# A change to a kernel

A Trainium2 kernel in Tile for eight cores. Each change is traced through the code before it is run; then its result is given, and at the end why.

## The reference

~~~python
import numpy as np
import jax
import jax.numpy as jnp
def _softmax(x, axis=-1):
    return jax.nn.softmax(x, axis=axis)
def _gelu(x):
    return jax.nn.gelu(x, approximate=True)
def _silu(x):
    return jax.nn.silu(x)
def _sigmoid(x):
    return jax.nn.sigmoid(x)
def _layernorm(x, axis=-1, eps=1e-05):
    m = jnp.mean(x, axis=axis, keepdims=True)
    v = jnp.var(x, axis=axis, keepdims=True)
    return (x - m) / jnp.sqrt(v + eps)
def _scatter_add(tgt, idx, src, axis=0):
    return tgt.at[idx].add(src)
def _segment_sum(src, seg, n):
    return jax.ops.segment_sum(src, seg, n)
kernel_name = 'mk_seq_preln_d1_jaxref_r4_28f100'
def setup_float32(seed: int=0):
    np.random.seed(seed)
    _w = jnp.asarray
    def _L0_attn_setup():
        import jax, jax.numpy as jnp
        import numpy as np
        D = 512
        EPS = 1e-05
        def _hgrn_scan(a, b):
            def comb(c1, c2):
                a1, b1 = c1
                a2, b2 = c2
                return (a1 * a2, b1 * a2 + b2)
            _, h = jax.lax.associative_scan(comb, (a, b), axis=1)
            return h
        key = jax.random.key(0)
        ks = jax.random.split(key, 6)
        B, T = (4, 1024)
        gain = 2 ** (-2.5)
        scale = gain * np.sqrt(6.0 / (D + D))
        def w(k):
            return jax.random.uniform(k, (D, D), jnp.float32, -scale, scale)
        return {'hidden_states': jax.random.normal(ks[0], (B, T, D), jnp.float32), 'Wi': w(ks[1]), 'Wf': w(ks[2]), 'Wg': w(ks[3]), 'Wo': w(ks[4]), 'g_norm_weight': jnp.ones((D,), jnp.float32)}
    _L0_attn_in = _L0_attn_setup()
    def _L0_ffn_setup():
        import jax, jax.numpy as jnp
        import numpy as np
        B_, S_, H_, O_ = (4, 512, 512, 512)
        E_, R_ = (8, 16)
        LORA_ALPHA = 16.0
        key = jax.random.key(0)
        ks = jax.random.split(key, 5)
        x = jax.random.normal(ks[0], (B_, S_, H_), dtype=jnp.float32)
        W = jax.random.normal(ks[1], (O_, H_), dtype=jnp.float32) * 0.02
        gate_w = jax.random.normal(ks[2], (E_, H_), dtype=jnp.float32) * 0.02
        A = jax.random.normal(ks[3], (E_, R_, H_), dtype=jnp.float32) * 0.02
        B = jax.random.normal(ks[4], (E_, O_, R_), dtype=jnp.float32) * 0.02
        return {'x': x, 'W': W, 'gate_w': gate_w, 'A': A, 'B': B}
    _L0_ffn_in = _L0_ffn_setup()
    _d = {'L0_attn_hidden_states': _L0_attn_in['hidden_states'], 'L0_attn_Wi': _L0_attn_in['Wi'], 'L0_attn_Wf': _L0_attn_in['Wf'], 'L0_attn_Wg': _L0_attn_in['Wg'], 'L0_attn_Wo': _L0_attn_in['Wo'], 'L0_attn_g_norm_weight': _L0_attn_in['g_norm_weight'], 'L0_ffn_W': _L0_ffn_in['W'], 'L0_ffn_gate_w': _L0_ffn_in['gate_w'], 'L0_ffn_A': _L0_ffn_in['A'], 'L0_ffn_B': _L0_ffn_in['B']}
    _x0 = _d['L0_attn_hidden_states']
    _d['L0_attn_hidden_states'] = jax.random.normal(jax.random.fold_in(jax.random.key(0), 1), (2, 2048, 512), dtype=_x0.dtype)
    del _x0
    return _d
def reference_float32(L0_attn_hidden_states, L0_attn_Wi, L0_attn_Wf, L0_attn_Wg, L0_attn_Wo, L0_attn_g_norm_weight, L0_ffn_W, L0_ffn_gate_w, L0_ffn_A, L0_ffn_B):
    def _L0_attn_ref(hidden_states, Wi, Wf, Wg, Wo, g_norm_weight):
        import jax, jax.numpy as jnp
        import numpy as np
        D = 512
        EPS = 1e-05
        def _hgrn_scan(a, b):
            def comb(c1, c2):
                a1, b1 = c1
                a2, b2 = c2
                return (a1 * a2, b1 * a2 + b2)
            _, h = jax.lax.associative_scan(comb, (a, b), axis=1)
            return h
        x = hidden_states
        i_raw = jnp.einsum('btd,de->bte', x, Wi)
        f_raw = jnp.einsum('btd,de->bte', x, Wf)
        i = jax.nn.silu(i_raw) * jax.nn.sigmoid(-f_raw)
        a = jnp.exp(jax.nn.log_sigmoid(f_raw))
        o = _hgrn_scan(a, i)
        g = jnp.einsum('btd,de->bte', x, Wg)
        rms = o * jax.lax.rsqrt(jnp.mean(o * o, axis=-1, keepdims=True) + EPS)
        o = rms * g_norm_weight * (g * jax.nn.sigmoid(g))
        return jnp.einsum('btd,de->bte', o, Wo)
    def _L0_ffn_ref(x, W, gate_w, A, B):
        import jax, jax.numpy as jnp
        import numpy as np
        B_, S_, H_, O_ = (4, 512, 512, 512)
        E_, R_ = (8, 16)
        LORA_ALPHA = 16.0
        bsz, seq, hid = x.shape
        E = gate_w.shape[0]
        x_flat = x.reshape(-1, hid)
        out = x_flat @ W.T
        logits = x_flat @ gate_w.T
        probs = jax.nn.softmax(logits, axis=-1)
        topk_w, topk_idx = jax.lax.top_k(probs, 2)
        topk_w = topk_w / jnp.sum(topk_w, axis=-1, keepdims=True)
        onehot = jax.nn.one_hot(topk_idx, E, dtype=x.dtype)
        wmat = jnp.einsum('tk,tke->te', topk_w, onehot) * LORA_ALPHA
        h = jnp.einsum('th,erh->etr', x_flat, A)
        hw = h * wmat.T[:, :, None]
        lora = jnp.einsum('etr,eor->to', hw, B)
        return (out + lora).reshape(bsz, seq, -1)
    x = L0_attn_hidden_states
    x = x + _L0_attn_ref(_layernorm(x, axis=-1), L0_attn_Wi, L0_attn_Wf, L0_attn_Wg, L0_attn_Wo, L0_attn_g_norm_weight)
    x = x + _L0_ffn_ref(_layernorm(x, axis=-1), L0_ffn_W, L0_ffn_gate_w, L0_ffn_A, L0_ffn_B)
    return x
_drawn_inputs = setup_float32
def setup_float32(seed=0):
    import zlib
    import numpy as np
    out = dict(_drawn_inputs(seed))
    spreads = {'L0_attn_g_norm_weight': (1.0, 0.6)}
    factors = {'L0_attn_Wf': 4.79}
    for name, (base, spread) in spreads.items():
        noise = np.random.default_rng([zlib.crc32(name.encode()), seed]).standard_normal(out[name].shape)
        drawn = base * np.exp(spread * noise) if base else spread * noise
        out[name] = jnp.asarray(drawn.astype(out[name].dtype))
    for name, factor in factors.items():
        out[name] = (out[name] * factor).astype(out[name].dtype)
    return out
def setup_inputs():
    return {k: jnp.asarray(v).astype(jnp.bfloat16) for k, v in setup_float32(0).items()}
def reference(**inputs):
    out = reference_float32(**{k: v.astype(jnp.float32) for k, v in inputs.items()})
    return jax.tree.map(lambda v: v.astype(jnp.bfloat16), out)
~~~

## The kernel

This version passes the check below.

~~~python
import contextlib
import concourse.bass as bass
import concourse.tile as tile
from concourse import mybir
from concourse.libnrt import PhysicalAddress, get_dma_mask_from_physical, logical_to_physical_core_id
from concourse.kernels.custom_comms.operand import DstId, remote_transfer
from concourse.masks import make_identity
BF = mybir.dt.bfloat16
F32 = mybir.dt.float32
U32 = mybir.dt.uint32
ALU = mybir.AluOpType
ACT = mybir.ActivationFunctionType
AX = mybir.AxisListType
ENG = mybir.EngineType
NT = 4
EPS = 1e-5
NP = 2 * NT
def input_shard_spec():
    return {"L0_attn_hidden_states": (None, ("core_a", "core_b", "hbm"), None)}
def _peer(arm, rank):
    root = arm.logical - arm.logical % 8
    ph = logical_to_physical_core_id(root + rank, arm.node_id_4 & 1, trn_type="TRN2")
    pa = PhysicalAddress.from_phys(ph, node_id=arm.node_id_4)
    return pa, get_dma_mask_from_physical(arm.pa.phys, ph)
def kernel(tc, ins, outs):
    nc = tc.nc
    x = ins["L0_attn_hidden_states"]
    out = outs[0]
    ov = out.rearrange("b (c s p) d -> p b c s d", c=8, s=2, p=128)
    kview = lambda w: w.rearrange("(k p) e -> p k e", p=128)
    with (
        tc.tile_pool(name="sb", bufs=1) as sb,
        tc.tile_pool(name="pm", bufs=4, space=bass.MemoryType.PSUM) as pm,
        tc.tile_pool(name="pt", bufs=2, space=bass.MemoryType.PSUM) as pt,
        tc.tile_pool(name="pq", bufs=2, space=bass.MemoryType.PSUM) as pq,
        contextlib.ExitStack() as man,
    ):
        man.enter_context(tc.manual_schedule(engines={ENG.PE, ENG.Activation, ENG.DVE, ENG.Pool, ENG.SP}))
        xt = [sb.tile([128, 512], BF, name=f"xt{t}") for t in range(NT)]
        W = {n: sb.tile([128, 4, 512], BF, name=n) for n in ("wf", "wi", "wg", "wo")}
        gn = sb.tile([128, 4], BF, name="gn")
        bw = sb.tile([128, 8, 4, 16], BF, name="bw")
        wT = sb.tile([128, 4, 512], BF, name="wT")
        agT = sb.tile([128, 4, 144], BF, name="agT")
        aw = sb.tile([128, 512], BF, name="aw")
        epst = sb.tile([128, 1], F32, name="epst")
        nc.vector.memset(epst[:], EPS)
        dum = sb.tile([128, 2], F32, name="dum")
        xin = lambda t: x[t // 2, (t % 2) * 128:(t % 2) * 128 + 128, :]
        nc.sync.dma_start(out=xt[0][:], in_=xin(0))
        nc.scalar.dma_start(out=xt[1][:], in_=xin(1))
        nc.scalar.activation(dum[:, 0:1], epst[:], ACT.Silu)
        nc.sync.dma_start(out=xt[2][:], in_=xin(2))
        nc.scalar.dma_start(out=aw[:], in_=ins["L0_ffn_A"].rearrange("e r h -> (e r) h"))
        nc.sync.dma_start(out=xt[3][:], in_=xin(3))
        nc.sync.dma_start(out=W["wf"][:], in_=kview(ins["L0_attn_Wf"]))
        nc.sync.dma_start(out=W["wi"][:], in_=kview(ins["L0_attn_Wi"]))
        for k in range(4):
            nc.sync.dma_start_transpose(out=wT[:, k, :], in_=ins["L0_ffn_W"][:, k * 128:(k + 1) * 128])
        nc.sync.dma_start(out=W["wg"][:], in_=kview(ins["L0_attn_Wg"]))
        nc.sync.dma_start(out=W["wo"][:], in_=kview(ins["L0_attn_Wo"]))
        nc.sync.dma_start(out=gn[:], in_=ins["L0_attn_g_norm_weight"].rearrange("(k p) -> p k", p=128))
        nc.sync.dma_start(out=bw[:], in_=ins["L0_ffn_B"].rearrange("e (p j) r -> p e j r", j=4))
        for k in range(4):
            nc.sync.dma_start(out=agT[:, k, 136:144],
                              in_=ins["L0_ffn_gate_w"][:, k * 128:(k + 1) * 128].rearrange("e p -> p e"))
        zero = sb.tile([128, 512], BF, name="zero")
        nc.vector.memset(zero[:], 0.0)
        ident = sb.tile([128, 128], BF, name="ident")
        make_identity(nc, ident[:])
        ones = sb.tile([128, 1], BF, name="ones")
        nc.gpsimd.memset(ones[:], 1.0 / 2048.0)
        mhalf = sb.tile([128, 4], F32, name="mhalf")
        nc.gpsimd.memset(mhalf[:], -0.5)
        iota8 = sb.tile([128, 8], U32, name="iota8")
        nc.gpsimd.iota(iota8[:], [[1, 8]], base=0, channel_multiplier=0, allow_small_or_imprecise_dtypes=True)
        xs = [sb.tile([128, 8, 8], F32, name=f"xs{h}") for h in range(2)]
        for h in range(2):
            nc.gpsimd.memset(xs[h][:, 0, :], 0.0)
            nc.gpsimd.memset(xs[h][:, 1:8, 0:4], 1.0)
            nc.gpsimd.memset(xs[h][:, 1:8, 4:8], 0.0)
        recv = [sb.tile([128, 7, 256], BF, name=f"recv{n}") for n in range(NP)]
        warm = pm.tile([128, 512], F32, name="mm")
        for _ in range(9):
            nc.tensor.matmul(warm[:], zero[:, 0:128], zero[:], start=True, stop=True)
        st = {t: sb.tile([128, 6], F32, name=f"st{t}") for t in (0, 1)}
        mv = {t: sb.tile([128, 2], F32, name=f"mv{t}") for t in (0, 1)}
        ve = [sb.tile([128, 1], F32, name=f"ve{t}") for t in range(NT)]
        rs = [sb.tile([128, 1], F32, name=f"rs{t}") for t in range(NT)]
        xn = [sb.tile([128, 512], BF, name=f"xn{t}") for t in range(NT)]
        xnT = [sb.tile([128, 4, 256], BF, name=f"xnT{h}") for h in range(2)]
        junk = sb.tile([128, 512], BF, name="junk")
        sums = {t: sb.tile([128, 1], F32, name=f"sum{t}") for t in (2, 3)}
        ssq = {t: sb.tile([128, 1], F32, name=f"ssq{t}") for t in (2, 3)}
        nm = {t: sb.tile([128, 1], F32, name=f"nm{t}") for t in (2, 3)}
        V, S, P, T = nc.vector, nc.scalar, nc.gpsimd, nc.tensor
        EN = {"V": V, "S": S, "P": P}
        def cp(eng, dst, src):
            if eng == "S":
                S.copy(dst, src)
            else:
                EN[eng].tensor_copy(dst, src)
        def bn(t):
            V.bn_stats(st[t][:], xt[t][:])
            V.bn_aggr(mv[t][:], st[t][:])
        def asum(t):
            S.activation(junk[:], xt[t][:], ACT.Identity, accum_out=sums[t][:])
        def nmean(t):
            V.tensor_scalar(nm[t][:], sums[t][:], -1.0 / 512.0, None, ALU.mult)
        def assq(t):
            S.activation(junk[:], xt[t][:], ACT.Square, bias=nm[t][:], accum_out=ssq[t][:])
        def rstd(t):
            if t < 2:
                P.tensor_scalar(ve[t][:], mv[t][:, 1:2], 1.0, EPS, ALU.mult, ALU.add)
            else:
                P.tensor_scalar(ve[t][:], ssq[t][:], 1.0 / 512.0, EPS, ALU.mult, ALU.add)
            P.tensor_tensor(rs[t][:], ve[t][:], mhalf[:, 0:1], ALU.pow)
        def n(t):
            if t >= 2:
                V.tensor_scalar(xn[t][:], xt[t][:], nm[t][:], rs[t][:], ALU.add, ALU.mult)
            else:
                V.tensor_scalar(xn[t][:], xt[t][:], mv[t][:, 0:1], rs[t][:], ALU.subtract, ALU.mult)
        tbp = {}
        def tb(t):
            tbp[t] = (pt if t < 2 else pq).tile([128, 4, 128], BF, name="tp" if t < 2 else "hl")
            for k in range(4):
                T.transpose(tbp[t][:, k, :], xn[t][:, k * 128:(k + 1) * 128], ident[:])
        def tbv(t, eng="V"):
            cp(eng, xnT[t // 2][:, :, (t % 2) * 128:(t % 2) * 128 + 128], tbp[t][:])
        bn(0)
        rstd(0)
        bn(1)
        asum(2)
        asum(3)
        nmean(2)
        n(0)
        rstd(1)
        nmean(3)
        assq(2)
        assq(3)
        n(1)
        rstd(2)
        rstd(3)
        tb(0)
        tbv(0)
        tb(1)
        tbv(1)
        gnf = sb.tile([128, 4], F32, name="gnf")
        aa = sb.tile([128, 4, 512], F32, name="aa")
        na = sb.tile([128, 4, 512], BF, name="na")
        hh = sb.tile([128, 4, 512], F32, name="hh")
        bb_ = sb.tile([128, 4, 512], BF, name="bb")
        si = sb.tile([128, 4, 512], BF, name="si")
        sg = sb.tile([128, 4, 512], BF, name="sg")
        thf = sb.tile([128, 4, 512], F32, name="thf")
        st8 = [sb.tile([128, 8], F32, name=f"st8{h}") for h in range(2)]
        hin = [sb.tile([128, 4, 8], F32, name=f"hin{h}") for h in range(2)]
        q1 = [sb.tile([128, 4, 128], F32, name=f"q1{h}") for h in range(2)]
        q2 = [sb.tile([128, 4, 64], F32, name=f"q2{h}") for h in range(2)]
        wos = sb.tile([128, 4, 512], BF, name="wos")
        bw2 = sb.tile([128, 4, 8, 16], BF, name="bw2")
        wmu = sb.tile([128, 4], F32, name="wmu")
        wmc = sb.tile([128, 4], BF, name="wmc")
        xc = [sb.tile([128, 512], BF, name=f"xc{t}") for t in range(NT)]
        bT = sb.tile([128, 512], BF, name="bT")
        cch = {}
        if True:
            hsl = lambda H: slice(H * 256, H * 256 + 256)
            fi, gp, ab = {}, {}, {}
            def cc():
                cch[0] = man.enter_context(tc.collective(
                    replica_groups=[list(range(8))], shared_outs=[a[:] for a in xs + recv], sems=2 + NP))
            def gnf_():
                P.tensor_scalar(gnf[:], gn[:], -0.5, 0.0, ALU.mult, ALU.add)
            def wmn(k):
                S.activation(junk[:], W["wo"][:, k, :], ACT.Identity, scale=1.0 / 512.0, accum_out=wmu[:, k:k + 1])
            def wmc_():
                P.tensor_tensor(wmc[:], wmu[:], gnf[:], ALU.mult)
            def wos_(k):
                P.tensor_scalar(wos[:, k, :], W["wo"][:, k, :], wmu[:, k:k + 1], gnf[:, k:k + 1], ALU.subtract, ALU.mult)
            def xc_(t, eng):
                if t < 2:
                    args = (mv[t][:, 0:1], None, ALU.subtract) if eng == "V" else (mv[t][:, 0:1], 0.0, ALU.subtract, ALU.add)
                else:
                    args = (nm[t][:], None, ALU.add) if eng == "V" else (nm[t][:], 0.0, ALU.add, ALU.add)
                EN[eng].tensor_scalar(xc[t][:], xt[t][:], *args)
            def agm():
                ab[0] = pt.tile([128, 4, 128], BF, name="tp")
                for k in range(4):
                    T.transpose(ab[0][:, k, 0:128], aw[:, k * 128:(k + 1) * 128], ident[:])
            def agv(eng):
                cp(eng, agT[:, :, 0:128], ab[0][:])
            def bc():
                P.tensor_copy(bw2[:].rearrange("p j e r -> p e j r"), bw[:])
            def bmm():
                ab[1] = pt.tile([128, 4, 128], BF, name="tp")
                for k in range(4):
                    T.transpose(ab[1][:, k, :], bw2[:, k].rearrange("p e r -> p (e r)"), ident[:])
            def btv(eng):
                dst = bT[:].rearrange("q (p j) -> q j p", j=4)
                if eng == "S":
                    S.activation(dst, ab[1][:], ACT.Copy, scale=-8.0)
                else:
                    V.tensor_scalar(dst, ab[1][:], -8.0, None, ALU.mult)
            def gh():
                P.tensor_scalar(agT[:, :, 128:136], agT[:, :, 136:144], 0.5, 0.0, ALU.mult, ALU.add)
            def pair(w, q, H):
                ps = pm.tile([128, 2, 256], F32, name="mm")
                for i in range(2):
                    e = 2 * q + i
                    for k in range(4):
                        T.matmul(ps[:, i, :], w[:, k, e * 128:(e + 1) * 128], xnT[H][:, k, :], start=k == 0, stop=k == 3)
                return ps
            def fh(q, h):
                if h == 0:
                    fi["f", q, 0] = pm.tile([128, 2, 256], F32, name="mm")
                c = slice(h * 128, h * 128 + 128)
                for i in range(2):
                    e = 2 * q + i
                    for k in range(4):
                        T.matmul(fi["f", q, 0][:, i, c], W["wf"][:, k, e * 128:(e + 1) * 128], xnT[0][:, k, c],
                                 start=k == 0, stop=k == 3)
            def fm(q, H):
                fi["f", q, H] = pair(W["wf"], q, H)
            def im(q, H):
                fi["i", q, H] = pair(W["wi"], q, H)
            def gm(q, H):
                gp[q, H] = pair(W["wg"], q, H)
            def gs(q, H):
                S.activation(sg[:, 2 * q:2 * q + 2, hsl(H)], gp[q, H][:], ACT.Silu)
            def ft(q, H):
                S.activation(thf[:, 2 * q:2 * q + 2, hsl(H)], fi["f", q, H][:], ACT.Tanh, scale=0.5)
            def fa(e, H, eng):
                if eng == "S":
                    S.activation(aa[:, e, hsl(H)], thf[:, e, hsl(H)], ACT.Copy, scale=0.5, bias=0.5)
                else:
                    EN[eng].tensor_scalar(aa[:, e, hsl(H)], thf[:, e, hsl(H)], 0.5, 0.5, ALU.mult, ALU.add)
            def sl(e, H):
                S.activation(si[:, e, hsl(H)], fi["i", e // 2, H][:, e % 2, :], ACT.Silu)
            def bb(e, H, eng):
                d, a, b = bb_[:, e, hsl(H)], thf[:, e, hsl(H)], si[:, e, hsl(H)]
                if eng == "V":
                    V.scalar_tensor_tensor(d, a, -1.0, b, ALU.add, ALU.mult)
                else:
                    P.tensor_scalar(na[:, e, hsl(H)], a, 1.0, -1.0, ALU.mult, ALU.add)
                    P.tensor_tensor(d, na[:, e, hsl(H)], b, ALU.mult)
            def hs(e, H):
                V.tensor_tensor_scan(hh[:, e, hsl(H)], aa[:, e, hsl(H)], bb_[:, e, hsl(H)], 0.0, ALU.mult, ALU.add)
            def qa(e, H, eng):
                o_ = H * 256
                EN[eng].tensor_tensor(q1[H][:, e, :], aa[:, e, o_:o_ + 128], aa[:, e, o_ + 128:o_ + 256], ALU.mult)
            def qb(e, H, eng):
                EN[eng].tensor_tensor(q2[H][:, e, :], q1[H][:, e, 0:64], q1[H][:, e, 64:128], ALU.mult)
            def qr(H, lo, hi):
                V.tensor_reduce(st8[H][:, lo:hi], q2[H][:, lo:hi, :], axis=AX.X, op=ALU.mult)
            def st_(H):
                V.tensor_copy(st8[H][:, 4:8].unsqueeze(2), hh[:, :, H * 256 + 255:H * 256 + 256])
            def ex(H):
                cc_ = cch[0]
                for arm in tc.SwitchCoreId([ENG.Pool]):
                    rank = arm.logical % 8
                    if rank < 7:
                        tr_, used = [], 0
                        for d in range(7, rank, -1):
                            pa, reach = _peer(arm, d)
                            m = 0
                            for free in (reach & ~used, reach):
                                for bit in range(16):
                                    if free >> bit & 1 and bin(m).count("1") < 2:
                                        m |= 1 << bit
                            used |= m
                            tr_.append(remote_transfer(
                                dst_ids=[DstId(rid=pa.rid, pnc=pa.pnc)], dma_engine_mask=m,
                                remote_sem=cc_.sems[H].sem, src=st8[H][:], dst=xs[H][:, 1 + rank, :]))
                        cc_.remote_dma_fused(tr_)
                    else:
                        cc_.wait_entry_barrier(synchronizes=[xs[H][:]])
                    if rank > 0:
                        cc_.wait_inc(cc_.sems[H], 2 * rank, acquire=[xs[H][:]])
            def hin_(H):
                for e in range(4):
                    V.tensor_tensor_scan(hin[H][:, e, :], xs[H][:, :, e], xs[H][:, :, 4 + e], 0.0, ALU.mult, ALU.add)
            ob = sb.tile([128, NT, 4, 128], BF, name="ob")
            osq = sb.tile([128, NT, 4, 128], BF, name="osq")
            uu = sb.tile([128, NT, 4, 128], BF, name="uu")
            small = {}
            def sm(n, t, w=1, dt=F32):
                if (n, t) not in small:
                    small[n, t] = sb.tile([128, w], dt, name=f"{n}{t}")
                return small[n, t]
            big = {}
            def bg(n, t, shape, dt=BF):
                if (n, t) not in big:
                    big[n, t] = sb.tile(shape, dt, name=f"{n}{t}")
                return big[n, t]
            acc, hl, fo, ssp, tpx, hpx = {}, {}, {}, {}, {}, {}
            tsl = lambda t: slice(t * 128, t * 128 + 128)
            def os(t, e):
                ini = hin[t // 2][:, e, 7:8] if t % 2 == 0 else ob[:, t - 1, e, 127:128]
                V.tensor_tensor_scan(ob[:, t, e, :], aa[:, e, tsl(t)], bb_[:, e, tsl(t)], ini, ALU.mult, ALU.add)
            def sq(t, e):
                S.activation(osq[:, t, e, :], ob[:, t, e, :], ACT.Square)
            def sqa(t):
                S.activation(osq[:, t], ob[:, t], ACT.Square)
            def u(t, eng):
                EN[eng].tensor_tensor(uu[:, t], ob[:, t], sg[:, :, tsl(t)], ALU.mult)
            def keep(t, n):
                if t not in acc:
                    acc[t] = pm.tile([128, 512], F32, name="mm")
                for _ in range(n):
                    T.matmul(acc[t][:], zero[:, 0:128], zero[:], start=True, stop=True)
            def wo(t):
                if t not in acc:
                    acc[t] = pm.tile([128, 512], F32, name="mm")
                for e in range(4):
                    T.matmul(acc[t][:], uu[:, t, e, :], wos[:, e, :], start=e == 0, stop=e == 3)
            def ssm(t):
                ssp[t] = pq.tile([128, 2], F32, name="hl")
                for e in range(4):
                    T.matmul(ssp[t][:, 0:1], osq[:, t, e, :], ones[:], start=e == 0, stop=e == 3)
            def mac(t):
                for e in range(4):
                    T.matmul(ssp[t][:, 1:2], uu[:, t, e, :], wmc[:, e:e + 1], start=e == 0, stop=e == 3)
            def sse(t):
                V.tensor_scalar(sm("sse", t)[:], ssp[t][:, 0:1], EPS, None, ALU.add)
            def mn1(t):
                mx, op = (mv[t][:, 0:1], ALU.add) if t < 2 else (nm[t][:], ALU.subtract)
                V.scalar_tensor_tensor(sm("m1", t)[:], ssp[t][:, 1:2], sm("r", t)[:], mx, ALU.mult, op)
            def x1p(t, eng):
                d, a, m = bg("x1p", t, [128, 512])[:], bg("x1", t, [128, 512])[:], sm("m1", t)[:]
                if eng == "S":
                    S.activation(d, a, ACT.Identity, bias=m)
                elif eng == "V":
                    V.tensor_scalar(d, a, m, None, ALU.add)
                else:
                    P.tensor_scalar(d, a, m, 0.0, ALU.add, ALU.add)
            def rpow(t):
                P.tensor_tensor(sm("r", t)[:], sm("sse", t)[:], mhalf[:, 0:1], ALU.pow)
            def x1f(t):
                V.scalar_tensor_tensor(bg("x1", t, [128, 512])[:], acc[t][:], sm("r", t)[:], xc[t][:], ALU.mult, ALU.add)
            def vsq(t):
                S.activation(bg("sqj", t, [128, 512])[:], bg("x1", t, [128, 512])[:], ACT.Square, accum_out=sm("vq", t)[:])
            def vpow(t):
                P.tensor_scalar(sm("v2", t)[:], sm("vq", t)[:], 1.0 / 512.0, EPS, ALU.mult, ALU.add)
                P.tensor_tensor(sm("rs2", t)[:], sm("v2", t)[:], mhalf[:, 0:1], ALU.pow)
            def tr(t):
                x1 = bg("x1", t, [128, 512])
                tpx[t] = pt.tile([128, 4, 128], F32, name="tp")
                for k in range(4):
                    T.matmul(tpx[t][:, k, :], x1[:, k * 128:(k + 1) * 128], ident[:], start=k == 0, stop=k == 3)
            def xtv(t, eng):
                cp(eng, bg("xT", t, [128, 4, 128])[:], tpx[t][:])
            def hlm(t):
                hl[t] = pq.tile([128, 144], F32, name="hl")
                for k in range(4):
                    T.matmul(hl[t][:], bg("xT", t, [128, 4, 128])[:, k, :], agT[:, k, :], start=k == 0, stop=k == 3)
            def wm_(t):
                fo[t] = pm.tile([128, 512], F32, name="mm")
                for k in range(4):
                    T.matmul(fo[t][:], bg("xT", t, [128, 4, 128])[:, k, :], wT[:, k, :], start=k == 0, stop=False)
            def g1(t):
                V.max(sm("m8", t, 8)[:], hl[t][:, 128:136])
            def lm(t):
                V.scalar_tensor_tensor(
                    sm("lm", t, 8)[:], sm("m8", t, 8)[:, 1:2].to_broadcast([128, 8]), sm("m8", t, 8)[:, 0:1],
                    hl[t][:, 136:144], ALU.add, ALU.subtract)
            def g2b(t):
                V.max_index(sm("ix", t, 8, U32)[:], sm("m8", t, 8)[:], hl[t][:, 128:136])
            def tanh(t):
                S.activation(sm("th", t, 8)[:], sm("lm", t, 8)[:], ACT.Tanh, scale=sm("rs2", t)[:])
            def g4(t):
                V.tensor_tensor(
                    bg("kk", t, [128, 2, 8], F32)[:], iota8[:].unsqueeze(1).to_broadcast([128, 2, 8]),
                    sm("ix", t, 8, U32)[:, 0:2].unsqueeze(2).to_broadcast([128, 2, 8]), ALU.is_equal)
            def g5(t, eng):
                kk = bg("kk", t, [128, 2, 8], F32)
                EN[eng].tensor_tensor(sm("k2", t, 8)[:], kk[:, 0, :], kk[:, 1, :], ALU.add)
            def g6(t):
                V.scalar_tensor_tensor(sm("wm", t, 8)[:], sm("th", t, 8)[:], -1.0, sm("k2", t, 8)[:], ALU.add, ALU.mult)
            def g7(t):
                V.tensor_tensor(
                    bg("hw", t, [128, 8, 16])[:], hl[t][:, 0:128].rearrange("p (e r) -> p e r", r=16),
                    sm("wm", t, 8)[:].unsqueeze(2).to_broadcast([128, 8, 16]), ALU.mult)
            def hpm(t):
                hpx[t] = pt.tile([128, 128], BF, name="tp")
                T.transpose(hpx[t][:], bg("hw", t, [128, 8, 16])[:].rearrange("p e r -> p (e r)"), ident[:])
            def htv(t, eng):
                cp(eng, bg("hT", t, [128, 128])[:], hpx[t][:])
            def bm(t):
                T.matmul(fo[t][:], bg("hT", t, [128, 128])[:], bT[:], start=False, stop=True)
            ots = {}
            def fin(t, i):
                lo, hi = i * 256, i * 256 + 256
                if t not in ots:
                    ots[t] = sb.tile([128, 2, 256], BF, name=f"ot{t}")
                V.scalar_tensor_tensor(ots[t][:, i, :], fo[t][:, lo:hi], sm("rs2", t)[:], bg("x1p", t, [128, 512])[:, lo:hi],
                                       ALU.mult, ALU.add)
            def snd(t, i):
                ot = ots[t]
                cc_ = cch[0]
                n_ = 2 * t + i
                c = slice(i * 256, i * 256 + 256)
                for arm in tc.SwitchCoreId([ENG.Pool, ENG.SP]):
                    rank = arm.logical % 8
                    if rank == 0:
                        nc.sync.dma_start(out=ov[:, t // 2, 0, t % 2, c], in_=ot[:, i, :])
                        cc_.wait_entry_barrier(synchronizes=[recv[n_][:]])
                        cc_.wait_inc(cc_.sems[2 + n_], 3 * 16 + 4 * 8, acquire=[recv[n_][:]])
                        nc.sync.dma_start(out=ov[:, t // 2, 1:8, t % 2, c], in_=recv[n_][:])
                    else:
                        pa, mask = _peer(arm, 0)
                        cc_.remote_dma(recv[n_][:, rank - 1, :], ot[:, i, :], remote_sem=cc_.sems[2 + n_],
                                       pid=pa.pnc, routing_id=pa.rid, dma_engine_mask=mask)
            xc_(1, "V")
            fh(1,0)
            fh(1,1)
            ft(1,0)
            fa(2,0, "P")
            fh(0,0)
            xc_(0, "V")
            xc_(2, "V")
            n(2)
            n(3)
            fa(3,0, "S")
            im(1,0)
            qa(3,0, "V")
            tb(2)
            tb(3)
            fh(0,1)
            sl(2,0)
            sl(3,0)
            tbv(2, "V")
            bb(2,0, "V")
            tbv(3, "S")
            ft(0,0)
            im(0,0)
            bb(3,0, "V")
            fm(1,1)
            fa(1,0, "S")
            qa(2,0, "P")
            im(1,1)
            gm(1,0)
            qb(3,0, "P")
            hs(2,0)
            qr(0,3,4)
            hs(3,0)
            qb(2,0, "P")
            cc()
            fa(0,0, "P")
            sl(0,0)
            bb(0,0, "V")
            sl(1,0)
            ft(1,1)
            bb(1,0, "V")
            qa(1,0, "P")
            wmn(0)
            sl(2,1)
            qa(0,0, "P")
            hs(0,0)
            sl(3,1)
            hs(1,0)
            qb(1,0, "P")
            qb(0,0, "P")
            qr(0,0,3)
            st_(0)
            bb(2,1, "V")
            fa(3,1, "P")
            fa(2,1, "S")
            gnf_()
            bb(3,1, "V")
            qa(3,1, "P")
            gm(0,0)
            wmn(2)
            wos_(0)
            hs(2,1)
            ex(0)
            qb(3,1, "P")
            hs(3,1)
            hin_(0)
            qr(1,3,4)
            wmn(3)
            gs(1,0)
            wmn(1)
            agm()
            fm(0,1)
            os(0,0)
            os(0,1)
            im(0,1)
            gm(0,1)
            os(0,3)
            os(0,2)
            os(1,1)
            sq(0,0)
            gs(0,0)
            wos_(3)
            ft(0,1)
            sq(0,3)
            sq(0,2)
            sq(0,1)
            os(1,0)
            u(0, "V")
            qa(2,1, "P")
            fa(0,1, "S")
            ssm(0)
            sl(0,1)
            os(1,3)
            sl(1,1)
            sse(0)
            os(1,2)
            bb(0,1, "V")
            gh()
            wmc_()
            qb(2,1, "P")
            wos_(1)
            wos_(2)
            u(1, "V")
            qa(0,1, "P")
            sq(1,0)
            wo(0)
            rpow(0)
            sq(1,3)
            mac(0)
            sq(1,1)
            sq(1,2)
            bb(1,1, "P")
            fa(1,1, "S")
            qa(1,1, "P")
            qb(0,1, "P")
            ssm(1)
            x1f(0)
            hs(0,1)
            sse(1)
            qb(1,1, "P")
            hs(1,1)
            rpow(1)
            wo(1)
            tr(0)
            qr(1,0,3)
            agv("S")
            st_(1)
            mn1(0)
            x1f(1)
            vsq(0)
            mac(1)
            gs(0,1)
            gm(1,1)
            xtv(0, "S")
            x1p(0, "S")
            hlm(0)
            ex(1)
            mn1(1)
            g1(0)
            tr(1)
            lm(0)
            g2b(0)
            hin_(1)
            g4(0)
            vpow(0)
            vsq(1)
            wm_(0)
            xtv(1, "S")
            os(2,3)
            hlm(1)
            tanh(0)
            gs(1,1)
            bc()
            os(2,2)
            os(2,1)
            bmm()
            g1(1)
            g5(0, "P")
            vpow(1)
            g6(0)
            os(2,0)
            sq(2,2)
            u(2, "P")
            wm_(1)
            sq(2,1)
            lm(1)
            sq(2,3)
            g7(0)
            hpm(0)
            g2b(1)
            sq(2,0)
            os(3,0)
            g4(1)
            g5(1, "P")
            os(3,2)
            os(3,1)
            btv("S")
            tanh(1)
            ssm(2)
            g6(1)
            sse(2)
            os(3,3)
            htv(0, "S")
            sq(3,0)
            sq(3,1)
            x1p(1, "P")
            mac(2)
            bm(0)
            rpow(2)
            wo(2)
            g7(1)
            u(3, "V")
            sq(3,2)
            sq(3,3)
            xc_(3, "P")
            hpm(1)
            htv(1, "S")
            ssm(3)
            fin(0,0)
            x1f(2)
            sse(3)
            wo(3)
            vsq(2)
            snd(0,0)
            rpow(3)
            tr(2)
            mac(3)
            mn1(2)
            fin(0,1)
            bm(1)
            xtv(2, "S")
            hlm(2)
            x1f(3)
            tr(3)
            fin(1,0)
            mn1(3)
            snd(0,1)
            g1(2)
            g2b(2)
            vsq(3)
            vpow(2)
            lm(2)
            snd(1,0)
            g4(2)
            fin(1,1)
            tanh(2)
            g5(2, "P")
            g6(2)
            wm_(2)
            snd(1,1)
            g7(2)
            xtv(3, "S")
            hpm(2)
            hlm(3)
            g1(3)
            vpow(3)
            x1p(2, "S")
            g2b(3)
            htv(2, "S")
            lm(3)
            g4(3)
            g5(3, "P")
            x1p(3, "S")
            bm(2)
            fin(2,0)
            tanh(3)
            g6(3)
            snd(2,0)
            g7(3)
            fin(2,1)
            snd(2,1)
            wm_(3)
            hpm(3)
            htv(3, "S")
            bm(3)
            fin(3,0)
            fin(3,1)
            snd(3,0)
            snd(3,1)
~~~

## The check

Each version is built for the chip and then run in the instruction-level simulator with its race detector on. The run must end, and the outputs must be finite and agree with the reference within bounds. A version can fail by a data race, a semaphore race, a deadlock, NaN or inf, wrong values, a read of memory that it has not written, or a refusal by the build. The simulator fills memory that was never written with NaN and refuses most reads of bytes that still belong to an earlier tile. Tile gives a tile its slot at its first write; tiles of one tag take their slots in the order in which the code first writes them, while other ready work may be reordered; a deadlock over slots is found when the kernel is built. The race detector takes semaphore waits and drains, with what follows from them, as order. Queue order serves between TensorE's matmuls and transposes, except in the row-tile case below; on another engine it does not order a compute instruction's write after an earlier compute instruction's read, whatever the distance. It also counts as data races, when nothing orders them, two engines on one PSUM bank and 32-partition quadrant, reads included; two matmuls from different row tiles of one tiling mode into one bank and quadrant; and two Pool instructions in which different Q7 cores both read or both write the same 16 partitions, the cores being counted from each operand's start partition. A wait on an engine's compute instruction covers its earlier compute instructions. Most reads of SBUF or PSUM bytes last written under another tensor's name are refused, padding included.

## Change 1, to the kernel above

~~~diff
--- before.py
+++ after.py
@@ -160,6 +160,7 @@
         wos = sb.tile([128, 4, 512], BF, name="wos")
         bw2 = sb.tile([128, 4, 8, 16], BF, name="bw2")
         wmu = sb.tile([128, 4], F32, name="wmu")
+        gnp = sb.tile([128, 4], F32, name="gnp")
         wmc = sb.tile([128, 4], BF, name="wmc")
         xc = [sb.tile([128, 512], BF, name=f"xc{t}") for t in range(NT)]
         bT = sb.tile([128, 512], BF, name="bT")
@@ -172,13 +173,14 @@
                     replica_groups=[list(range(8))], shared_outs=[a[:] for a in xs + recv], sems=2 + NP))
             def gnf_():
                 P.tensor_scalar(gnf[:], gn[:], -0.5, 0.0, ALU.mult, ALU.add)
+                P.tensor_scalar(gnp[:], gn[:], 0.5, 0.0, ALU.mult, ALU.add)
             def wmn(k):
-                S.activation(junk[:], W["wo"][:, k, :], ACT.Identity, scale=1.0 / 512.0, accum_out=wmu[:, k:k + 1])
+                S.activation(junk[:], W["wo"][:, k, :], ACT.Identity, scale=-1.0 / 512.0, accum_out=wmu[:, k:k + 1])
             def wmc_():
-                P.tensor_tensor(wmc[:], wmu[:], gnf[:], ALU.mult)
-            def wos_(k):
-                P.tensor_scalar(wos[:, k, :], W["wo"][:, k, :], wmu[:, k:k + 1], gnf[:, k:k + 1], ALU.subtract, ALU.mult)
-            def xc_(t, eng):
+                P.tensor_tensor(wmc[:], wmu[:], gnp[:], ALU.mult)
+            def wos_(k, eng):
+                EN[eng].tensor_scalar(wos[:, k, :], W["wo"][:, k, :], wmu[:, k:k + 1], gnf[:, k:k + 1], ALU.add, ALU.mult)
+            def xc_(t, eng="V"):
                 if t < 2:
                     args = (mv[t][:, 0:1], None, ALU.subtract) if eng == "V" else (mv[t][:, 0:1], 0.0, ALU.subtract, ALU.add)
                 else:
@@ -411,259 +413,259 @@
                         pa, mask = _peer(arm, 0)
                         cc_.remote_dma(recv[n_][:, rank - 1, :], ot[:, i, :], remote_sem=cc_.sems[2 + n_],
                                        pid=pa.pnc, routing_id=pa.rid, dma_engine_mask=mask)
-            xc_(1, "V")
+            xc_(0)
+            n(2)
             fh(1,0)
             fh(1,1)
+            fh(0,0)
+            n(3)
             ft(1,0)
-            fa(2,0, "P")
-            fh(0,0)
-            xc_(0, "V")
-            xc_(2, "V")
-            n(2)
-            n(3)
+            im(1,0)
+            xc_(1)
+            tb(2)
             fa(3,0, "S")
-            im(1,0)
-            qa(3,0, "V")
-            tb(2)
             tb(3)
-            fh(0,1)
             sl(2,0)
             sl(3,0)
+            qa(3,0, "V")
+            fh(0,1)
+            tbv(3, "S")
             tbv(2, "V")
             bb(2,0, "V")
-            tbv(3, "S")
+            im(0,0)
             ft(0,0)
-            im(0,0)
+            fa(2,0, "P")
+            fa(0,0, "S")
+            sl(0,0)
+            qb(3,0, "P")
+            qa(2,0, "P")
             bb(3,0, "V")
-            fm(1,1)
-            fa(1,0, "S")
-            qa(2,0, "P")
-            im(1,1)
-            gm(1,0)
-            qb(3,0, "P")
+            fm(0,1)
+            cc()
+            sl(1,0)
+            qb(2,0, "P")
+            qr(0,3,4)
             hs(2,0)
-            qr(0,3,4)
             hs(3,0)
-            qb(2,0, "P")
-            cc()
-            fa(0,0, "P")
-            sl(0,0)
+            ft(0,1)
+            wmn(2)
+            im(0,1)
+            fa(1,0, "P")
             bb(0,0, "V")
-            sl(1,0)
-            ft(1,1)
+            qa(0,0, "P")
             bb(1,0, "V")
+            agm()
+            qb(0,0, "P")
             qa(1,0, "P")
-            wmn(0)
-            sl(2,1)
-            qa(0,0, "P")
             hs(0,0)
-            sl(3,1)
+            qb(1,0, "P")
             hs(1,0)
-            qb(1,0, "P")
-            qb(0,0, "P")
+            sl(0,1)
             qr(0,0,3)
             st_(0)
-            bb(2,1, "V")
-            fa(3,1, "P")
-            fa(2,1, "S")
+            fa(0,1, "P")
             gnf_()
-            bb(3,1, "V")
-            qa(3,1, "P")
+            sl(1,1)
+            bb(0,1, "V")
+            bb(1,1, "V")
+            qa(0,1, "P")
+            hs(0,1)
+            ex(0)
+            hin_(0)
+            fa(1,1, "S")
+            hs(1,1)
             gm(0,0)
-            wmn(2)
-            wos_(0)
-            hs(2,1)
-            ex(0)
-            qb(3,1, "P")
-            hs(3,1)
-            hin_(0)
-            qr(1,3,4)
+            gm(1,0)
+            wos_(2, "P")
+            wmn(1)
+            fm(1,1)
+            wos_(1, "P")
             wmn(3)
-            gs(1,0)
-            wmn(1)
-            agm()
-            fm(0,1)
+            wmn(0)
+            im(1,1)
             os(0,0)
             os(0,1)
-            im(0,1)
+            gs(1,0)
+            gs(0,0)
             gm(0,1)
+            ft(1,1)
             os(0,3)
+            os(1,1)
+            sq(0,3)
+            sq(0,1)
             os(0,2)
-            os(1,1)
             sq(0,0)
-            gs(0,0)
-            wos_(3)
-            ft(0,1)
-            sq(0,3)
             sq(0,2)
-            sq(0,1)
+            fa(2,1, "S")
+            ssm(0)
+            sl(2,1)
+            os(1,3)
+            u(0, "V")
             os(1,0)
-            u(0, "V")
-            qa(2,1, "P")
-            fa(0,1, "S")
-            ssm(0)
-            sl(0,1)
-            os(1,3)
-            sl(1,1)
             sse(0)
             os(1,2)
-            bb(0,1, "V")
+            bb(2,1, "V")
+            fa(3,1, "S")
+            sl(3,1)
+            bb(3,1, "V")
+            wmc_()
+            wos_(0, "P")
+            sq(1,3)
+            qa(1,1, "P")
+            wos_(3, "P")
+            qb(0,1, "P")
+            qb(1,1, "P")
+            qa(2,1, "P")
+            rpow(0)
+            u(1, "P")
+            qa(3,1, "P")
+            qb(2,1, "P")
+            sq(1,2)
+            sq(1,1)
+            sq(1,0)
+            gs(0,1)
+            qb(3,1, "P")
+            mac(0)
+            wo(0)
+            gm(1,1)
+            x1f(0)
+            ssm(1)
+            hs(2,1)
+            sse(1)
+            hs(3,1)
+            rpow(1)
             gh()
-            wmc_()
-            qb(2,1, "P")
-            wos_(1)
-            wos_(2)
-            u(1, "V")
-            qa(0,1, "P")
-            sq(1,0)
-            wo(0)
-            rpow(0)
-            sq(1,3)
-            mac(0)
-            sq(1,1)
-            sq(1,2)
-            bb(1,1, "P")
-            fa(1,1, "S")
-            qa(1,1, "P")
-            qb(0,1, "P")
-            ssm(1)
-            x1f(0)
-            hs(0,1)
-            sse(1)
-            qb(1,1, "P")
-            hs(1,1)
-            rpow(1)
+            qr(1,0,3)
+            tr(0)
+            agv("S")
+            qr(1,3,4)
+            st_(1)
+            gs(1,1)
+            mac(1)
+            mn1(0)
             wo(1)
-            tr(0)
-            qr(1,0,3)
-            agv("S")
-            st_(1)
-            mn1(0)
+            ex(1)
+            xtv(0, "S")
             x1f(1)
-            vsq(0)
-            mac(1)
-            gs(0,1)
-            gm(1,1)
-            xtv(0, "S")
-            x1p(0, "S")
             hlm(0)
-            ex(1)
-            mn1(1)
             g1(0)
             tr(1)
-            lm(0)
+            vsq(0)
+            x1p(0, "S")
+            wm_(0)
+            mn1(1)
             g2b(0)
-            hin_(1)
-            g4(0)
             vpow(0)
             vsq(1)
-            wm_(0)
+            bc()
+            lm(0)
             xtv(1, "S")
+            hin_(1)
+            tanh(0)
+            g4(0)
+            g5(0, "P")
+            os(2,2)
             os(2,3)
             hlm(1)
-            tanh(0)
-            gs(1,1)
-            bc()
-            os(2,2)
             os(2,1)
+            vpow(1)
+            g1(1)
             bmm()
-            g1(1)
-            g5(0, "P")
-            vpow(1)
             g6(0)
+            wm_(1)
             os(2,0)
+            u(2, "P")
+            g2b(1)
+            g7(0)
+            lm(1)
             sq(2,2)
-            u(2, "P")
-            wm_(1)
+            sq(2,3)
+            hpm(0)
             sq(2,1)
-            lm(1)
-            sq(2,3)
-            g7(0)
-            hpm(0)
-            g2b(1)
+            os(3,1)
+            g4(1)
+            os(3,3)
+            g5(1, "P")
             sq(2,0)
-            os(3,0)
-            g4(1)
-            g5(1, "P")
-            os(3,2)
-            os(3,1)
+            ssm(2)
             btv("S")
             tanh(1)
-            ssm(2)
+            htv(0, "S")
+            os(3,2)
             g6(1)
+            bm(0)
             sse(2)
-            os(3,3)
-            htv(0, "S")
-            sq(3,0)
-            sq(3,1)
-            x1p(1, "P")
-            mac(2)
-            bm(0)
-            rpow(2)
-            wo(2)
+            os(3,0)
             g7(1)
             u(3, "V")
+            x1p(1, "S")
+            fin(0,0)
+            wo(2)
             sq(3,2)
+            sq(3,1)
+            hpm(1)
+            sq(3,0)
+            xc_(2, "P")
+            rpow(2)
             sq(3,3)
-            xc_(3, "P")
-            hpm(1)
+            ssm(3)
+            x1f(2)
+            mac(2)
+            snd(0,0)
+            sse(3)
+            rpow(3)
+            wo(3)
+            fin(0,1)
+            tr(2)
             htv(1, "S")
-            ssm(3)
-            fin(0,0)
-            x1f(2)
-            sse(3)
-            wo(3)
+            xc_(3, "V")
+            bm(1)
+            mn1(2)
+            x1f(3)
             vsq(2)
-            snd(0,0)
-            rpow(3)
-            tr(2)
+            fin(1,0)
+            snd(0,1)
+            vpow(2)
+            xtv(2, "S")
             mac(3)
-            mn1(2)
-            fin(0,1)
-            bm(1)
-            xtv(2, "S")
             hlm(2)
-            x1f(3)
+            snd(1,0)
+            g1(2)
+            vsq(3)
+            g2b(2)
             tr(3)
-            fin(1,0)
-            mn1(3)
-            snd(0,1)
-            g1(2)
-            g2b(2)
-            vsq(3)
-            vpow(2)
             lm(2)
-            snd(1,0)
             g4(2)
             fin(1,1)
             tanh(2)
             g5(2, "P")
+            snd(1,1)
             g6(2)
             wm_(2)
-            snd(1,1)
+            xtv(3, "S")
+            mn1(3)
             g7(2)
-            xtv(3, "S")
+            vpow(3)
+            x1p(3, "V")
             hpm(2)
             hlm(3)
             g1(3)
-            vpow(3)
             x1p(2, "S")
+            htv(2, "S")
+            bm(2)
             g2b(3)
-            htv(2, "S")
             lm(3)
             g4(3)
+            wm_(3)
             g5(3, "P")
-            x1p(3, "S")
-            bm(2)
+            tanh(3)
             fin(2,0)
-            tanh(3)
             g6(3)
+            g7(3)
             snd(2,0)
-            g7(3)
+            hpm(3)
             fin(2,1)
             snd(2,1)
-            wm_(3)
-            hpm(3)
             htv(3, "S")
             bm(3)
             fin(3,0)
~~~

### Trace

1. Hunks in diff order.
 - New tile `gnp` [128,4] F32 in pool `sb`, which is 16 bytes per partition.
 - `gnf_` gains a second Pool `tensor_scalar` that writes `gnp`. `wmn` flips its scale to -1/512. `wmc_` multiplies by `gnp`. `wos_` takes an engine and uses `ALU.add`. `xc_` gets a default engine.
 - The call list is permuted. This touches tag "mm" (4 slots), "tp" (2), "hl" (2), the collective opening `cc()`, `ex`, `snd`, and the engine letters of several calls: `fa`, `bb(1,1)`, `u(1)`, `x1p(1)`, `x1p(3)`, `xc_(3)`.

2. Algebra of the first hunks. `wmu` now holds -mean(Wo row). `wos` = (W + wmu)·(-0.5·gn) = (W - mean)·(-0.5·gn), the old value. `wmc` = (-mean)·(0.5·gn) = mean·(-0.5·gn), the old value. The sign flip cancels in both places, and those are the only readers of `wmu`.

3. Is `gnp` written before it is read? `gnf_()` stands after `fa(0,1, "P")`; the reader `wmc_()` comes after `bb(3,1, "V")`, later on the same engine. `wmc_` also needs all four columns of `wmu`: `wmn(2)`, `wmn(1)`, `wmn(3)`, `wmn(0)` all precede it. Each `wos_` call has its column: `wmn(2)` before `wos_(2)`, `wmn(1)` before `wos_(1)`, and 0 and 3 before `wos_(0)` and `wos_(3)`. The two pointer scalars of `wos_` are both F32, and every operand is in SBUF, so Pool may take it.

4. "mm" slots, four banks. Warm takes s0, f(1,0) s1, f(0,0) s2, i(1,0) s3. `im(0,0)` takes warm's slot, since warm has no reader. `fm(0,1)` needs a free slot: `ft(1,0)` stands earlier, so f(1,0) is released. `im(0,1)` follows `sl(2,0)`, `sl(3,0)` and `ft(0,0)`, so i(1,0) and f(0,0) are free.
 Then `gm(0,0)`, `gm(1,0)`, `fm(1,1)`, `im(1,1)` need four slots together. Before `gm(0,0)` the code has issued `sl(0,0)`, `sl(1,0)`, `ft(0,1)`, `sl(0,1)`, `sl(1,1)`, so all four old tiles have their last reader behind them by the time they are needed. `gm(0,1)` follows `gs(1,0)` and `gs(0,0)`, which free two.

5. "mm", later half. At `wo(0)` the earlier readers `ft(1,1)`, `sl(2,1)`, `sl(3,1)`, `gs(0,1)` are all past. acc0 then g(1,1) fit; `x1f(0)` frees acc0, `gs(1,1)` frees g(1,1), then acc1, fo0, fo1, with `x1f(1)` before `wm_(0)`. acc2 makes three live; acc3 at `wo(3)` makes at most four, and `x1f(2)` is already past. fo2 and fo3 come after `fin(1,1)`. No release lies behind its own waiter.

6. "tp", two banks. `tb(0)` and `tb(1)` are read by `tbv(0)` and `tbv(1)`. ab0 (`agm`) and tpx0 (`tr(0)`) are live together, which is exactly two. `tr(1)` needs one free: `agv("S")` and `xtv(0, "S")` stand before it. `bmm` comes after `xtv(1, "S")`. `hpm(0)` beside ab1 gives two. `hpm(1)` follows `btv` and `htv(0)`. `tr(2)` precedes `htv(1)`: live are hp1 and tpx2, two. `tr(3)` follows both `htv(1)` and `xtv(2)`. `hpm(2)` follows `xtv(3)`, and `hpm(3)` follows `htv(2)`. It fits.

7. "hl", two banks. The transposes `tb(2)` and `tb(3)` are read by `tbv(3)` and `tbv(2)`, then ssp0 and ssp1 follow. `hlm(0)` needs ssp0 released, whose last accessor is `mn1(0)`; that stands just before `wo(1)`, ahead of `hlm(0)`. `hlm(1)` needs ssp1: `mn1(1)` follows `wm_(0)`, still ahead. `ssm(2)` needs hl0: `g7(0)` is earlier. `ssm(3)` needs hl1: `g7(1)` is earlier. `hlm(2)` needs ssp2: `mac(2)` then `mn1(2)` are earlier. `hlm(3)` needs ssp3: `mac(3)` stands before `hlm(2)`, and `mn1(3)` after `xtv(3)`, both ahead of `hlm(3)`. This was the tightest tag, and each release precedes its taker.

8. Moved reads, first half of the sequence. Does `qr(0,0,3)` have q2 columns 0, 1, 2? `qb(2,0)`, `qb(0,0)`, `qb(1,0)` all precede it, and `qr(0,3,4)` follows `qb(3,0)`. `st_(0)` needs four `hs(.,0)`: 2, 3, 0, 1 are done. `hs(0,0)` needs `fa(0,0, "S")` and `bb(0,0)`; `hs(1,0)` needs `fa(1,0, "P")`. `hs(1,1)` comes after `fa(1,1, "S")`. `fm(0,1)` needs both `tbv` of half 1, and they are above. `ft(0,0)` follows `fh(0,0)` and `fh(0,1)`.

9. Is the carry chain of half 1 complete before `ex(1)`? `qa` for 0, 1, 2, 3 and `qb` for 0, 1, 2, 3 of H=1 all precede `qr(1,0,3)` and `qr(1,3,4)`; `hs(2,1)` and `hs(3,1)` precede `st_(1)`, which precedes `ex(1)`. `hin_(1)` then precedes the `os(2,.)`. For the second tile of a half, `os(1,1)` uses `ob[:,0,1,127]` from `os(0,1)`, and likewise for 3, 0, 2. `u(0)` follows all `os(0,.)` and both `gs(.,0)`; `u(2)` and `u(3)` follow both `gs(.,1)`.

10. Second half. `hlm(0)` needs agT columns 0:128 (`agv`), 128:136 (`gh`) and 136:144 (load), all earlier. `bm(0)` follows `btv` and `htv(0)`. `x1f(2)` follows `xc_(2, "P")`; `x1f(3)` follows `xc_(3, "V")`. `fin(1,0)` needs `x1p(1, "S")` and `vpow(1)`; `fin(2,0)` needs `x1p(2, "S")`; `fin(3,0)` needs `x1p(3, "V")`, which follows `mn1(3)`. `tanh(3)` follows `vpow(3)` and `lm(3)`. Nothing is read unwritten.

11. Engine legality. The moved Pool calls (`u(1)`, `fa`, `qa`) read and write SBUF only; the Trainium skill's PSUM page bars Pool from PSUM, and none of these names a PSUM tile. `x1p(3, "V")` uses the existing V branch. `na` now has no writer, and no reader either, because `bb(1,1)` went to V; a tile that is never written takes no slot.

12. Two groups in one bank: `fh(0,1)` starts after `fh(0,0)` has finished all its k, in other columns; `mac` starts after `ssm` is complete. The skill's PSUM page says `first_mm` clears bits, not data, so finished sums remain.

13. Cross-core waits. `cc()` still follows the Pool memsets of `xs`. `ex(0)` waits for 2·rank increments from lower ranks, which send before they wait; rank 0 waits for none, so the chain ends. Rank 0's waits in `snd` depend on peers that need only `ex(0)` and `ex(1)`, both ahead of rank 0's first `snd`. The `snd` order is (0,0),(0,1),(1,0),(1,1),(2,0)... on every core, and each wait has its own semaphore.

14. Weighing. No fault was found. The riskiest new access is the "hl" slot for `hlm(3)`, closed by `mn1(3)` standing ahead of it after the `mac(3)` that feeds it. The sign change is closed by `gnp` and `ALU.add`. The forecast is a pass.

Verdict before the run: it passes the check (chance of passing: 88 in 100).

### Result

The version passed the check.

## Why change 1 passed

A near version gave wrong values:

~~~text
AssertionError: relative error 4.305129e-02 > 2e-2
assert 0.04305129146905583 < 0.02
~~~

From that version to this one (the hunks that bear on the fault; 2 others are left out):

~~~diff
--- before.py
+++ after.py
@@ -173,12 +174,12 @@
             def gnf_():
                 P.tensor_scalar(gnf[:], gn[:], -0.5, 0.0, ALU.mult, ALU.add)
+                P.tensor_scalar(gnp[:], gn[:], 0.5, 0.0, ALU.mult, ALU.add)
             def wmn(k):
-                S.activation(junk[:], W["wo"][:, k, :], ACT.Identity, scale=1.0 / 512.0, accum_out=wmu[:, k:k + 1])
+                S.activation(junk[:], W["wo"][:, k, :], ACT.Identity, scale=-1.0 / 512.0, accum_out=wmu[:, k:k + 1])
             def wmc_():
-                P.tensor_tensor(wmc[:], wmu[:], gnf[:], ALU.mult)
-            def wos_(k):
-                A_=[(gnf[:, k:k + 1], wmu[:, k:k + 1], ALU.mult, ALU.add),(wmu[:, k:k + 1], -0.5, ALU.subtract, ALU.mult),(wmu[:, k:k + 1], -0.5, ALU.add, ALU.mult),(gnf[:, k:k + 1], wmu[:, k:k + 1], ALU.add, ALU.mult)]
-                P.tensor_scalar(wos[:, k, :], W["wo"][:, k, :], *A_[k])
-            def xc_(t, eng):
+                P.tensor_tensor(wmc[:], wmu[:], gnp[:], ALU.mult)
+            def wos_(k, eng):
+                EN[eng].tensor_scalar(wos[:, k, :], W["wo"][:, k, :], wmu[:, k:k + 1], gnf[:, k:k + 1], ALU.add, ALU.mult)
+            def xc_(t, eng="V"):
                 if t < 2:
                     args = (mv[t][:, 0:1], None, ALU.subtract) if eng == "V" else (mv[t][:, 0:1], 0.0, ALU.subtract, ALU.add)
~~~

The change breaks most easily where it flips the sign in `wmn`. With `scale=-1.0 / 512.0`, `wmu[:, k]` holds minus the row mean of Wo. Its only readers are `wos_` and `wmc_`, and both were rewritten to match.

In `wos_`, `wmu[:, k:k + 1], gnf[:, k:k + 1], ALU.add, ALU.mult` gives (W − mean)·(−0.5·gn). `wmc_` multiplies by `gnp`, which is +0.5·gn, so `wmc` is again −0.5·gn·mean. Both equal the passing kernel's values. `gnf_()` writes `gnp` before `wmc_()` reads it.

The near version kept the positive mean in `wmu` and picked `*A_[k]` for each k:
- k=0 computed W·gnf + mean, without the factor gn on the mean.
- k=1 computed (W − mean)·(−0.5), without gn.
- k=2 computed (W + mean)·(−0.5), with the wrong sign and without gn.
- k=3 computed (W + gnf)·mean.

None is (W − mean)·gnf, while the inputs draw `L0_attn_g_norm_weight` with spread 0.6. So `wo` summed wrong weights, which accounts for `relative error 4.305129e-02 > 2e-2`; the share of each k was not run apart. The rule comes from the code: the operands and ops of `wos_` must reproduce (W − mean)·(−0.5·gn) for every k.

On a chip. No chip run of this version is shown, and a pass in the simulator leaves that open.

The trace in hindsight. The forecast was right. Step 2 decided it, with the algebra of `wmu`, `wos` and `wmc`; step 3 closed the write of `gnp` before its read.

Step 13 is loose in "`ex(0)` waits for 2·rank increments": the `wait_inc` here itself executes nothing and holds no engine. The count 2·rank gates later uses of `xs[H]`, here the reads in `hin_`; these stand after the join of the arms, so they wait for the largest count over the arms, up to which the join pads the others. Likewise, of "Rank 0's waits in `snd`", the `wait_inc` gates the output DMA that reads `recv[n_]`. The conclusion that the chain ends stands.

Step 1's list of changed engine letters, and step 11's list of moved Pool calls, leave out `xc_(2)`, which goes from "V" to "P"; it names only SBUF tiles, so step 11's conclusion holds.

The slot counts in steps 4 to 7 recount correctly. The pass settles the doubts over "hl" and "mm" slots for this build.

To carry over. When a change flips the sign of a stored statistic, or chooses a tensor_scalar's operands by index, expand the two-op formula for every reader and every index and compare it with the old value.
